# Shifted-patch vision transformer layer with attention and top-k token routing

A Trainium2 kernel in raw Bass, and a series of changes to it. Each change is traced through the code, then its result is given.

The kernel handles 64 images in four tiles of 16, each tile split into two units of three groups of up to 111 tokens. Every engine but SP works through its own share of one common list of pieces, `TURN`, in which up and down belong to the tile before, halo, copy, squares, turn and patch 0 to 2 to the tile after, and the rest to the current tile. Each unit owns three PSUM banks through `bank(u, k)`, while patch, up, down and turn of all tiles alternate on banks 6 and 7 through `spare(n)`. The PE writes the spare banks, ACT reads them for patch, up and turn, and DVE reads them for down. Only semaphores order the engines: those that the pieces of `TURN` raise count `PER` = 24 per tile, so a wait names a tile by `tile.b` and a piece by `US` = 12, `GS` = 4, `UP` = 2 or `TS_` = 3.

## The inputs

The reference program's inputs, by name, type and shape:

~~~text
x: float32 [64, 3, 96, 96]
cls_tok: float32 [1, 1, 192]
L0_tok_ln_gamma: float32 [3840]
L0_tok_ln_beta: float32 [3840]
L0_tok_W: float32 [3840, 192]
L0_tok_b: float32 [192]
L0_attn_W: float32 [1, 192, 576]
L0_ffn_g1: float32 [192]
L0_ffn_b1: float32 [192]
L0_ffn_g2: float32 [192]
L0_ffn_b2: float32 [192]
L0_ffn_Wr: float32 [192]
L0_ffn_br: float32 []
L0_ffn_Wq: float32 [192, 192]
L0_ffn_bq: float32 [192]
L0_ffn_Wk: float32 [192, 192]
L0_ffn_bk: float32 [192]
L0_ffn_Wv: float32 [192, 192]
L0_ffn_bv: float32 [192]
L0_ffn_Wo: float32 [192, 192]
L0_ffn_bo: float32 [192]
L0_ffn_Wm: float32 [192, 192]
L0_ffn_bm: float32 [192]
L0_ffn_W1: float32 [192, 768]
L0_ffn_bf1: float32 [768]
L0_ffn_W2: float32 [768, 192]
L0_ffn_bf2: float32 [192]
~~~

## The kernel

This version passes the check below. Parts that the changes do not touch are left out, as marked.

~~~python
from contextlib import ExitStack
import concourse.bass as bass
from concourse import mybir
F32 = mybir.dt.float32
BF16 = mybir.dt.bfloat16
ALU = mybir.AluOpType
ACT = mybir.ActivationFunctionType
AX_X = mybir.AxisListType.X
B, C, HW = 64, 3, 96
PS = 16
NP = HW // PS
POS = NP * NP + 1
D = 192
DH2 = D // 2
SH = 5
FEAT = PS * PS * SH * C
HEADS, DH = 12, 16
HH = HEADS // 2
F = 768
FC = F // 128
TOPK = max(1, int(round(0.15 * POS)))
EPS = 1e-5
IB = 16
ITERS = B // IB
UNITS = 2
GI = 3
GROUPS = 3
SLOTS = GI * GROUPS
GT = GI * POS
UT = SLOTS * POS
UR = [min(UT, IB * POS - u * UT) for u in range(UNITS)]
SEL = GI * TOPK
USEL = SEL * GROUPS
HS = HH * SEL
XP = NP * IB
ROWS = PS + 2
MAIN = C * PS * PS
EDGE = 2 * C * PS
WIN = MAIN + 2 * EDGE
KW = MAIN // 128
CH = KW + 2
WCOL = D + 2
CHUNK = [128] * KW + [EDGE, EDGE + 1]
PER = 24
GS = PER // (UNITS * GROUPS)
US = PER // UNITS
TJOBS = 16
TS_ = PER // (TJOBS // 2)
UP = US // FC
TURN = """
    sums.0 patch.3 halo.0 copy.0 copy.1 token.0 patch.4 copy.2 copy.3 patch.5 up.0 norm1.0 copy.4 copy.5
    sums.1 up.1 flip1.0 up.2 token.1 uv.0 up.3 norm1.1 flip1.1 score.0 uv.1 score.1 up.4
    weigh.0 up.5 up.6 weigh.1 attend.0 up.7 attend.1 up.8 squares.0
    norm2.0 up.9 up.10 norm2.1 squares.1 flip2.0 up.11 flip2.1 squares.2
    project.0 down.0 project.1 squares.3 router.0 down.1 router.1 squares.4
    rank.0 down.2 rank.1 squares.5 pool.0 down.3 pool.1 down.4
    pick.0 down.5 pick.1 turn.0 turn.1 query.0 turn.2 turn.3 query.1 turn.4 turn.5
    logits.0 turn.6 turn.7 logits.1 turn.8 turn.9 shares.0 turn.10 turn.11 shares.1 turn.12 turn.13
    flip3.0 turn.14 turn.15 flip3.1 context.0 patch.0 context.1 out.0 patch.1 out.1
    scatter.0 patch.2 scatter.1 norm3.0 norm3.1 flip4.0 flip4.1
"""
def plan(before, after):
    order = []
    for item in TURN.split():
        name, k = item.split(".")
        k = int(k)
        if name in ("up", "down"):
            wanted = before
        elif name in ("halo", "copy", "squares", "turn") or (name == "patch" and k < GROUPS):
            wanted = after
        else:
            wanted = True
        if wanted:
            order.append((name, k))
    return order
def prologue():
    order = [("halo", 0)] + [("copy", n) for n in range(NP)] + [("attn", 0), ("qk", 0)]
    for n in range(NP):
        order += ([("shift", n)] if n < SH else []) + [("squares", n)]
    for j in range(CH):
        order += [("turn", 2 * j), ("turn", 2 * j + 1), ("window", j)]
    return order + [("colsum", 0), ("patch", 0), ("rows", 0), ("patch", 1), ("bias", 0), ("patch", 2), ("ready", 0)]
AFTER_LAST = [("up", n) for n in range(UNITS * FC)] + [("down", n) for n in range(UNITS * GROUPS)]
DIAG = 128 + PS
BAND = DIAG + PS * PS
EROW = (C - 1 + C) * PS
ECOL = (2 * C - 1) * PS + PS // 2
ZC = 2 * D + 2
NEG = -1e30
def vit_tower(nc, A, out):
    x_d, cls_d = A["x"], A["cls_tok"]
    with ExitStack() as ctx:
        def sb(name, shape, dt=F32):
            return ctx.enter_context(nc.sbuf_tensor(name, shape, dt))
        def sem(name):
            return ctx.enter_context(nc.semaphore(name))
        ps = ctx.enter_context(nc.psum_tensor("ps", [128, 8, 512], F32))
        ident = sb("ident", [128, 128])
        ones = sb("ones", [128, 128])
        same = sb("same", [GT, GI, POS])
        before = sb("before", [GT, GI, POS])
# ... lines 102 to 122 left out
        tok_bias = sb("tok_bias", [GT, D])
        w_attn = sb("w_attn", [DH2, 2, 3 * D])
        w_qT = sb("w_qT", [DH2, 2, D])
        w_kT = sb("w_kT", [DH2, 2, D])
        w_qk = sb("w_qk", [DH2, 2, D])
        gcol = sb("gcol", [DH2, 4, 2])
        wz = sb("wz", [DH2 + 1, 2, ZC + 2 * D])
        wz_b = sb("wz_b", [1, ZC + 2 * D])
        wo = sb("wo", [DH2 + 1, 2, D])
        w1 = sb("w1", [DH2 + 1, 2, F])
        w1_b = sb("w1_b", [1, F])
        w2 = sb("w2", [128, FC, D])
        w2_flat = w2[:].rearrange("p m d -> p (m d)")
        band = w2_flat[:, 0:BAND]
        band_left, band_right = [w2_flat[:, BAND + k * 256:BAND + (k + 1) * 256] for k in range(2)]
        row_sel = sb("row_sel", [128, 2, EROW + EDGE])
        col_sel = sb("col_sel", [128, 2, ECOL + EDGE])
        bm_all = sb("bm_all", [GT, D])
        bf2_all = sb("bf2_all", [GT, D])
        strips = sb("strips", [XP, C, ROWS, HW])
        wins = sb("wins", [XP, NP, WIN + 1])
        wcnt = sb("wcnt", [XP, WIN])
        winT = sb("winT", [128, CH, UNITS, UT])
        def per_unit(name, shape):
            return [sb(f"{name}{u}", shape) for u in range(UNITS)]
        mom = per_unit("mom", [GT, 6, GROUPS])
        bn = per_unit("bn", [GT, GROUPS, 6])
        mv = per_unit("mv", [GT, GROUPS, 2])
        sc = per_unit("sc", [GT, 16, GROUPS])
        h = per_unit("h", [GT, GROUPS, D])
        e = per_unit("e", [GT, GROUPS, D])
# ... lines 154 to 187 left out
        STORED = 16 * UNITS * GROUPS
        class Tile:
            def __init__(self, eng, i):
                self.eng, self.i, self.b = eng, i, i * PER
            def wait(self, name, n):
                self.eng.wait_ge(s[name], self.b + n)
            def group(self, name, u, g):
                self.wait(name, US * u + GS * (g + 1))
            def unit(self, name, u):
                self.wait(name, US * (u + 1))
            def before(self, name, n=0):
                if self.i is not FIRST:
                    self.wait(name, -n)
        FIRST = 0
        def turns(eng, do):
            def run(i, order):
                for name, k in order:
                    if name in ("up", "down"):
                        tile = i - 1
                    elif name in ("halo", "copy", "squares", "turn") or (name == "patch" and k < GROUPS):
                        tile = i + 1
                    else:
                        tile = i
                    if name in do:
                        do[name](Tile(eng, tile), k)
            run(-1, prologue())
            run(0, plan(False, True))
            with eng.Fori(1, ITERS - 1) as i:
                run(i, plan(True, True))
            run(ITERS - 1, plan(True, False))
            run(ITERS, AFTER_LAST)
        def bank(u, k):
            return ps[:, 3 * u + k, :]
        def spare(n):
            return ps[:, 6 + n % 2, :]
        def win_src(j, half):
            return spare(half)[0:CHUNK[j], 0:3 * XP].rearrange("p (w h b) -> p b h w", w=3, h=NP)
        def win_dst(j, half):
            v = winT[0:CHUNK[j], j].rearrange("p u t -> p (u t)")[:, 0:IB * POS].rearrange("p (b q) -> p b q", q=POS)[:, :, 1:]
            return v.rearrange("p b (h w) -> p b h w", w=NP)[:, :, :, 3 * half:3 * half + 3]
        def v_bank(u, g):
            return bank(u, 1)[0:GT, g * D:(g + 1) * D] if g < 2 else bank(u, 2)[0:GT, 0:D]
        def o_bank(u, g):
            return bank(u, 0)[0:GT, g * D:(g + 1) * D] if g < 2 else bank(u, 1)[0:GT, 0:D]
        def pool_bank(u, g, n=D + 1, o=0):
            return bank(u, 0)[0:GT, g * 256 + o:g * 256 + n] if g < 2 else bank(u, 1)[0:GT, o:n]
        def x_bank(u, g):
            return bank(u, 0)[0:GT, g * 256:g * 256 + D] if g < 2 else bank(u, 1)[0:GT, 0:D]
        def real(u, g):
            return min(GT, UR[u] - GT * g)
        tok_rows = A["L0_tok_W"].rearrange("(a p f) d -> p a f d", a=2, f=SH * C)
        OFF = [0, 1, -1, PS, -PS]
# ... lines 240 to 243 left out
        def chunked(name):
            return A[name].rearrange("(c p) n -> p c n", c=2)
        def row(name):
            return A[name].rearrange("(a n) -> a n", a=1)
# ... lines 248 to 262 left out
        def _(sp):
            sp.wait_ge(s["strips_zero"], 1)
            def load_images(i):
                for y in range(NP):
                    r0, r1 = max(0, PS * y - 1), min(HW, PS * y + PS + 1)
                    o = r0 - (PS * y - 1)
                    sp.dma_start(strips[IB * y:IB * (y + 1), :, o:o + r1 - r0, :],
                                 x_d[bass.ds(i * IB, IB), :, r0:r1, :]).then_inc(s["x_in"], 16)
# ... lines 271 to 274 left out
            for k in range(SH):
                sp.dma_start(w_raw[:, :, C * k:C * (k + 1)], tok_rows[:, :, C * k:C * (k + 1)]).then_inc(s[f"d_tok{k}"], 16)
            sp.wait_ge(s["biases_zero"], 1)
            for dst, src in small:
# ... lines 279 to 282 left out
            with sp.Fori(0, ITERS - 1) as i:
                t = Tile(sp, i)
                t.wait("main_copied", PER)
                t.wait("edge_copied", PER)
                load_images(i + 1)
            with sp.Fori(0, ITERS) as i:
                t = Tile(sp, i)
                for u in range(UNITS):
                    for g in range(GROUPS):
                        t.group("fin_done", u, g)
                        sp.dma_start(out_rows[bass.ds(i * (IB * POS) + (u * UT + g * GT), real(u, g)), :],
                                     base[u][0:real(u, g), g, :]).then_inc(s["out_done"], 16)
            sp.wait_ge(s["out_done"], ITERS * STORED)
        @block.gpsimd
        def _(pool):
            g = nc.gpsimd
            done = [0]
            def step(ins):
                done[0] += 1
                ins.then_inc(s["c_pool"], 1)
                pool.wait_ge(s["c_pool"], done[0])
            step(g.memset(strips[:, :, 0, :], 0.0))
            g.memset(strips[:, :, ROWS - 1, :], 0.0).then_inc(s["strips_zero"], 1)
            def select(view, src, pattern, base, cm, op, fill=0.0):
                step(g.affine_select(out=view, in_=src, compare_op=op, fill=fill, base=base,
                                     pattern=pattern, channel_multiplier=cm))
            def blocks(view, step_, width, n, inner):
                step(g.memset(view, 1.0))
                select(view, view, [[-step_, n], *[[0, k] for k in inner]], 0, 1, ALU.is_ge)
                select(view, view, [[step_, n], *[[0, k] for k in inner]], width - 1, -1, ALU.is_ge)
            step(g.memset(px_sel[:], 1.0))
            select(px_sel[:, 0, :], px_sel[:, 0, :], [[-PS, 8]], -(PS - 1), 1, ALU.not_equal)
            select(px_sel[:, 1, :], px_sel[:, 1, :], [[-PS, 8]], 0, 1, ALU.not_equal)
            step(g.memset(band, 0.0))
            select(band, band, [[-1, BAND]], DIAG, 1, ALU.not_equal, 1.0)
            step(g.memset(ident[:], 0.0))
            select(ident[:], ident[:], [[-1, 128]], 0, 1, ALU.not_equal, 1.0)
            step(g.memset(row_sel[:], 0.0))
            step(g.memset(col_sel[:], 0.0))
            for side in range(2):
                view = row_sel[:, side, EROW:EROW + PS]
                select(view, view, [[-1, PS]], -side * (128 - PS), 1, ALU.not_equal, 1.0)
                view = col_sel[:, side, ECOL:ECOL + PS // 2]
                select(view, view, [[-PS, PS // 2]], -side * (PS - 1), 1, ALU.not_equal, 1.0)
            g.memset(minus_half[:], -0.5).then_inc(s["shifts_ready"], 1)
            w5 = wins[:, :, MAIN:WIN].rearrange("p w (k a c x) -> p w k a c x", k=2, a=2, c=C)
            st5 = strips[:].rearrange("p c y (w x) -> p c y w x", x=PS)
            def halo(t, _):
                pool.wait_ge(s["x_in"], (t.i + 1) * (16 * NP))
                if t.i is FIRST:
                    pool.wait_ge(s["pads_zero"], 4)
                t.before("tr_a")
                t.before("tr_d")
                for a in range(2):
                    src = st5[:, :, a * (ROWS - 1), :, :].rearrange("p c w x -> p w c x")
                    g.tensor_copy(w5[:, :, 0, a, :, :], src).then_inc(s["edge_copied"], PER // 4)
                for a in range(2):
                    x0 = PS - 1 if a == 0 else PS
                    src = strips[:, :, 1:PS + 1, x0:x0 + PS * (NP - 2) + 1:PS].rearrange("p c y w -> p w c y")
                    g.tensor_copy(w5[:, 1 - a:NP - a, 1, a, :, :], src).then_inc(s["edge_copied"], PER // 4)
            def rsqrt(t, u, src, dst, name, ready):
                t.unit(name, u)
                g.tensor_tensor(dst, src, minus_half[0:GT, 0:GROUPS], ALU.pow).then_inc(s[ready], US)
            def sums(t, u):
                rsqrt(t, u, mom[u][:, 3, :], mom[u][:, 4, :], "m_veps", "rp_ready")
            def token(t, u):
                rsqrt(t, u, sc[u][:, 0, :], sc[u][:, 1, :], "v1_ready", "r1_ready")
            def attend(t, u):
                t.unit("v2_ready", u)
                t.unit("v2b_ready", u)
                g.tensor_tensor(sc[u][:, 4:6, :], sc[u][:, 2:4, :],
                                minus_half[0:GT, 0:1].broadcast_to((GT, 2 * GROUPS)).rearrange("p (a g) -> p a g", a=2),
                                ALU.pow).then_inc(s["r2_ready"], US)
            def pool_(t, u):
                t.unit("mix1", u)
                g.tensor_tensor(tmp[u][:, :, 0:D], tmp[u][:, :, 0:D], proj[u][:, :, D:2 * D], ALU.add).then_inc(s["mix2"], US)
            def shares(t, u):
                t.unit("l_rcp", u)
                g.tensor_tensor(pr[u][:], pr[u][:], lsc[u][:, 3, :].rearrange("p (x a) -> p x a", a=1)
                                .broadcast_to((HS, 2 * GROUPS, GT)), ALU.mult).then_inc(s["pr_done"], US)
            def scatter(t, u):
                rsqrt(t, u, sc[u][:, 6, :], sc[u][:, 7, :], "v3_ready", "r3_ready")
                if t.i is not FIRST:
                    pool.wait_ge(s["out_done"], t.i * STORED)
                g.tensor_tensor(base[u][:], h[u][:], hid[u][:], ALU.add).then_inc(s["base1"], US)
                t.unit("base1", u)
# ... lines 369 to 399 left out
        def _(act):
            a_ = nc.scalar
            def copy(dst, src, name, n, scale=1.0):
                a_.activation(dst, src, ACT.Copy, scale=scale).then_inc(s[name], n)
            def copy_window(t, w):
                if w == 0:
                    act.wait_ge(s["x_in"], (t.i + 1) * (16 * NP))
                    t.before("tr_a")
                    t.before("tr_d")
                copy(wins[:, w, 0:MAIN].rearrange("p (c y x) -> p c y x", c=C, y=PS),
                     strips[:, :, 1:PS + 1, PS * w:PS * (w + 1)], "main_copied", GS)
            def squares(t, w):
                if w == 0:
                    t.wait("edge_copied", PER)
                t.wait("main_copied", GS * (w + 1))
                if w > 0:
# ... lines 416 to 419 left out
            def window(t, j):
                if j in (3, 7):
                    t_ = j // 2
                    act.wait_ge(s["window_mm"], j + 1)
                    n = 128 if j < KW else EDGE
                    copy(w_eff[0:n, j - 1:j + 1, 0:D], ps[0:n, t_, 0:2 * D].rearrange("p (c n) -> p c n", c=2), "window_a", 1)
            def turn(t, n):
                j, half = n // 2, n % 2
                t.wait("tr_d" if half else "tr_a", TS_ * (j + 1))
                if n == 0:
                    t.before("tok_mm")
                copy(win_dst(j, half), win_src(j, half), "ev_d" if half else "ev_a", TS_)
            def patch(t, n):
                u, g = divmod(n, GROUPS)
                t.group("tok_mm", u, g)
                if n == 0:
                    t.before("h_done")
                copy(raw[u][:, g, :], spare(n)[0:GT, 0:WCOL], "raw_ev", GS)
            def flip1(t, u):
                t.wait("eT_mm", US * u + US // 2)
                copy(eT[u][0:DH2, 0, :], bank(u, 0)[0:DH2, 0:UT], "eT_a", US)
            def uv(t, u):
                for m in range(2):
                    t.wait("u_mm", US * u + US // 2 * (m + 1))
                    copy(uT[u][:, m, :], bank(u, 2 - 2 * m)[0:DH2, 0:UT], "u_ev", US // 2)
            def score(t, u):
                t.unit("s_nb", u)
                for g in range(GROUPS):
                    a_.activation(at[u][:, g, :], bank(u, 0)[0:GT, g * GT:(g + 1) * GT], ACT.Exp, bias=sc[u][:, 9, g:g + 1],
                                  scale=D ** -0.5, accum_out=sc[u][:, 10, g:g + 1]).then_inc(s["at_exp"], GS)
            def weigh(t, u):
                t.unit("at_sum", u)
                for g in range(GROUPS):
                    t.group("v_mm", u, max(g, 1))
                    copy(vs[u][:, g, 0:D], v_bank(u, g), "v_ev", GS, sc[u][:, 11, g:g + 1])
            def flip2(t, u):
                t.wait("zT_mm", US * u + US // 2)
                copy(eT[u][0:DH2, 0, :], bank(u, 2)[0:DH2, 0:UT], "zT_a", US)
# ... lines 458 to 466 left out
            def router(t, u):
                t.unit("score", u)
                for g in range(GROUPS):
                    copy(sy[u][:, g, :], proj[u][:, g, D:2 * D + 1], "sy_done", GS, sc[u][:, 13, g:g + 1])
            def pick_(t, u):
                t.unit("zs_mm", u)
                copy(zselT[u][0:DH2], bank(u, 2)[0:DH2, 0:128].rearrange("p (c n) -> p c n", c=2)[:, :, 0:USEL], "zs_ev", US)
                copy(pickT[u][:], bank(u, 2)[0:USEL, 128:128 + UT], "pT_ev", US)
# ... lines 475 to 481 left out
            def flip3(t, u):
                t.wait("prT_mm", US * u + US // 2)
                copy(prT[u][:, 0, :], bank(u, 0)[0:GT, 0:GROUPS * HS], "prT_a", US)
            def out_(t, u):
                t.unit("ao_mm", u)
                copy(ao[u][:], bank(u, 2)[0:USEL, 0:D], "ao_ev", US)
            def flip4(t, u):
                t.wait("z2T_mm", US * u + US // 2)
                copy(z2T[u][0:DH2, 0, :], bank(u, 2)[0:DH2, 0:UT], "z2T_a", US)
            def up(t, k):
                u, m = divmod(k, FC)
                t.wait("up_mm", US * u + UP * (m + 1))
                if k == 0:
                    t.before("dn_mm")
                a_.activation(gelu_t[u][:, m, :], spare(m)[:, 0:UR[u]], ACT.Gelu).then_inc(s["gelu_done"], UP)
            def ready(t, _):
                act.wait_ge(s["weights_ready"], 1)
# ... lines 499 to 501 left out
        def _(dve):
            v = nc.vector
            done = [0]
            def step(ins):
                done[0] += 1
                ins.then_inc(s["c_dve"], 1)
                dve.wait_ge(s["c_dve"], done[0])
# ... lines 509 to 534 left out
            def attn(t, _):
                for k, dst in ((0, w_qT), (1, w_kT)):
                    dve.wait_ge(s["attn_mm"], 1 + k)
                    v.tensor_copy(dst[:], ps[0:DH2, k, 0:2 * D].rearrange("p (c n) -> p c n", c=2)).then_inc(s["attn_ev"], 1)
            def qk(t, _):
                dve.wait_ge(s["qk_mm"], 1)
                v.tensor_copy(w_qk[:], ps[0:DH2, 2, 0:2 * D].rearrange("p (c n) -> p c n", c=2)).then_inc(s["qk_ev"], 1)
            def shift(t, k):
                dve.wait_ge(s["beta_mm"], k + 1)
                view = w_raw[:, :, C * k:C * (k + 1)]
                gam = gb_raw[:, 0, :, C * k:C * (k + 1)].rearrange("p a (f n) -> p a f n", n=1).broadcast_to((128, 2, C, D))
                v.tensor_tensor(view, view, gam, ALU.mult).then_inc(s["gamma_done"], 1)
# ... lines 547 to 555 left out
            def colsum_(t, _):
                dve.wait_ge(s["colsum_mm"], 1)
                v.tensor_copy(colsum[:], ps[0:GT, 5, 0:D]).then_inc(s["colsum_ev"], 1)
                dve.wait_ge(s["d_small"], 16 * len(small))
                v.tensor_tensor(rows1[:, 1, :], ps[0:1, 5, 256:256 + D], rows1[:, 1, :], ALU.add).then_inc(s["token_bias"], 1)
# ... lines 561 to 569 left out
            def bias(t, _):
                dve.wait_ge(s["bias_mm"], 1)
                v.tensor_copy(tok_bias[:], ps[0:GT, 4, 0:D]).then_inc(s["weights_ready"], 1)
            def ready(t, _):
                dve.wait_ge(s["weights_ready"], 1)
                dve.wait_ge(s["consts_done"], 1)
            def squares(t, w):
                t.wait("cnt_ready", GS * (w + 1))
                if t.i is FIRST and w == 0:
                    dve.wait_ge(s["counts_done"], 5)
                v.tensor_tensor_reduce(wcnt[:], wcnt[:], counts[:], 1.0, 0.0, ALU.mult, ALU.add,
                                       wins[:, w, WIN:WIN + 1]).then_inc(s["cnt_used"], GS)
# ... lines 582 to 603 left out
            def normalise(u, src, r, name):
                for g in range(GROUPS):
                    v.tensor_scalar(e[u][:, g, :], src[u][:, g, :], mv[u][:, g, 0:1], sc[u][:, r, g:g + 1],
                                    ALU.subtract, ALU.mult).then_inc(s[name], GS)
# ... lines 608 to 622 left out
            def norm1(t, u):
                t.unit("r1_ready", u)
                normalise(u, h, 1, "e_done")
            def flip1(t, u):
                t.unit("eT_mm", u)
                v.tensor_copy(eT[u][0:DH2, 1, :], bank(u, 1)[0:DH2, 0:UT]).then_inc(s["eT_d"], US)
            def score(t, u):
                t.unit("s_mm", u)
                v.tensor_reduce(sc[u][:, 8, :], bank(u, 0)[0:GT, 0:UT].rearrange("p (g q) -> p g q", g=GROUPS), AX_X,
                                ALU.max).then_inc(s["s_max"], US)
                t.unit("s_max", u)
                v.tensor_scalar(sc[u][:, 9, :], sc[u][:, 8, :], -(D ** -0.5), None, ALU.mult).then_inc(s["s_nb"], US)
            def weigh(t, u):
                t.unit("at_exp", u)
                v.reciprocal(sc[u][:, 11, :], sc[u][:, 10, :]).then_inc(s["at_sum"], US)
            def attend(t, u):
                for g in range(GROUPS):
                    t.group("o_mm", u, max(g, 1))
                    v.tensor_tensor(h[u][:, g, :], h[u][:, g, :], o_bank(u, g), ALU.add).then_inc(s["h2_done"], GS)
                stats(t, u, h, "h2_done", "bn2", "bn2_agg",
                      [("v2_ready", 2, 1.0, EPS), ("v2b_ready", 3, 1.0 + EPS, EPS * EPS)])
            def norm2(t, u):
                t.unit("r2_ready", u)
                normalise(u, h, 5, "z_done")
            def flip2(t, u):
                t.unit("zT_mm", u)
                v.tensor_copy(eT[u][0:DH2, 1, :], bank(u, 1)[0:DH2, 0:UT]).then_inc(s["zT_d"], US)
                for g in range(GROUPS):
                    v.tensor_scalar(hid[u][:, g, :], h[u][:, g, :], mv[u][:, g, 0:1], sc[u][:, 4, g:g + 1],
                                    ALU.subtract, ALU.mult).then_inc(s["hid_done"], GS)
            def router(t, u):
                q = sc[u]
                t.unit("sg_exp", u)
                v.tensor_scalar(q[:, 14, :], q[:, 12, :], 1.0, None, ALU.add).then_inc(s["sg_add"], US)
                t.unit("sg_add", u)
                v.reciprocal(q[:, 13, :], q[:, 14, :]).then_inc(s["score"], US)
# ... lines 659 to 678 left out
            def pool_(t, u):
# ... lines 680 to 688 left out
                for g in range(GROUPS):
                    v.scalar_tensor_tensor(out=tmp[u][:, g, 0:D], in0=pool_bank(u, g, D), scalar=q[:, 8, g:g + 1], in1=bm_all[:],
                                           op0=ALU.mult, op1=ALU.add).then_inc(s["mix1"], GS)
            def query(t, u):
                t.unit("q_mm", u)
                for c in range(2):
                    src = bank(u, 2)[0:DH2, 64 * c:64 * c + USEL].rearrange("p (g a j) -> p g a j", g=GROUPS, a=1)
                    v.tensor_tensor(qblk[u][:, c].rearrange("p g (h j) -> p g h j", h=HH),
                                    src.broadcast_to((DH2, GROUPS, HH, SEL)),
                                    head_mask[:].rearrange("p (a h) j -> p a h j", a=1).broadcast_to((DH2, GROUPS, HH, SEL)),
                                    ALU.mult).then_inc(s["qb_done"], US // 2)
            def logits(t, u):
                q = lsc[u]
                t.unit("l_mm", u)
# ... lines 703 to 706 left out
                v.tensor_scalar(q[:, 1, :], q[:, 0, :], -(DH ** -0.5), None, ALU.mult).then_inc(s["l_nb"], US)
            def shares(t, u):
                t.unit("l_exp", u)
                v.reciprocal(lsc[u][:, 3, :], lsc[u][:, 2, :]).then_inc(s["l_rcp"], US)
                t.unit("mix2", u)
                t.unit("not_sel", u)
                t.unit("hid_done", u)
                for g in range(GROUPS):
                    v.scalar_tensor_tensor(out=hid[u][:, g, :], in0=tmp[u][:, g, 0:D], scalar=mom[u][:, 5, g:g + 1],
                                           in1=hid[u][:, g, :], op0=ALU.mult, op1=ALU.add).then_inc(s["mix3"], GS)
            def flip3(t, u):
                t.unit("prT_mm", u)
                v.tensor_copy(prT[u][:, 1, :], bank(u, 1)[0:GT, 0:GROUPS * HS]).then_inc(s["prT_d"], US)
            def context(t, u):
                t.unit("c_mm", u)
                v.tensor_tensor(ctm[u].rearrange("p (c g n) -> p c g n", c=2, g=GROUPS),
# ... lines 723 to 726 left out
                v.tensor_reduce(ctxT[u][0:DH2].rearrange("p c (g j) -> p (c g) j", g=GROUPS),
                                ctm[u].rearrange("p (x h j) -> p x j h", h=HH, j=SEL), AX_X, ALU.add).then_inc(s["ctx_done"], US)
            def scatter(t, u):
                for g in range(GROUPS):
                    t.group("x_mm", u, max(g, 1))
                    t.group("mix3", u, g)
                    v.tensor_tensor(hid[u][:, g, :], hid[u][:, g, :], x_bank(u, g), ALU.add).then_inc(s["hh_done"], GS)
                stats(t, u, hid, "hh_done", "bn3", "bn3_agg", [("v3_ready", 6, 1.0, EPS)])
            def norm3(t, u):
                t.unit("r3_ready", u)
                normalise(u, hid, 7, "z2_done")
            def flip4(t, u):
                t.unit("z2T_mm", u)
                v.tensor_copy(z2T[u][0:DH2, 1, :], bank(u, 1)[0:DH2, 0:UT]).then_inc(s["z2T_d"], US)
            def down(t, k):
                u, g = divmod(k, GROUPS)
                n = real(u, g)
                t.group("dn_mm", u, g)
                t.unit("base2", u)
                v.tensor_tensor(base[u][0:n, g, :], spare(k)[0:n, 0:D], base[u][0:n, g, :], ALU.add).then_inc(s["fin_done"], GS)
            turns(dve, dict(attn=attn, qk=qk, shift=shift, window=window, colsum=colsum_, rows=rows, bias=bias, ready=ready,
                            squares=squares, sums=sums, token=token, norm1=norm1, flip1=flip1, score=score, weigh=weigh,
# ... lines 749 to 752 left out
        def _(pe):
            t = nc.tensor
            def attn(tile, _):
                pe.wait_ge(s["shifts_ready"], 1)
                pe.wait_ge(s["d_attn"], 16)
                for k in range(2):
                    for c in range(2):
# ... lines 760 to 763 left out
            def qk(tile, _):
                pe.wait_ge(s["attn_ev"], 2)
                for m in range(2):
                    for c in range(2):
# ... lines 768 to 770 left out
            def shift(tile, k):
                if k == 0:
                    pe.wait_ge(s["d_gb"], 32)
                pe.wait_ge(s[f"d_tok{k}"], 16)
                for f in range(C * k, C * (k + 1)):
                    for a in range(2):
# ... lines 777 to 790 left out
            def window(tile, j):
                if j == 0:
                    pe.wait_ge(s["gamma_done"], SH)
                    pe.wait_ge(s["bands_done"], 2)
                    pe.wait_ge(s["qk_ev"], 1)
                    for a in range(2):
                        mats = [m for k in range(SH) for _, m in moves(k, a)]
# ... lines 798 to 801 left out
                if j < KW:
                    c, a = divmod(j, 2)
                    terms = [(m, w_raw[:, half, C * k + c, :]) for k in range(SH) for half, m in moves(k, a)]
                else:
                    o = o[0:EDGE]
                    terms = []
                    for q, side, k, first, stp in edges:
                        if q != j - KW:
                            continue
                        for c in range(C):
                            at_ = side * (EDGE // 2) + c * PS
                            if q == 1:
                                for half in range(2):
                                    lo = ECOL - at_ - half * (PS // 2)
                                    terms.append((col_sel[:, side, lo:lo + EDGE], w_raw[:, half, C * k + c, :]))
                            else:
                                lo = EROW - at_
                                terms.append((row_sel[:, side, lo:lo + EDGE], w_raw[:, side, C * k + c, :]))
                for n, (m, w) in enumerate(terms):
                    last = t.matmul(o, m, w, start=(n == 0), stop=(n == len(terms) - 1))
                last.then_inc(s["window_mm"], 1)
            def colsum_(tile, _):
                pe.wait_ge(s["window_a"], 2)
                pe.wait_ge(s["window_d"], 2)
                pe.wait_ge(s["count_ev"], 1)
                for j in range(CH):
                    n = min(CHUNK[j], 128) if j < KW else EDGE
                    last = t.matmul(ps[0:GT, 5, 0:D], ones[0:n, 0:GT], w_eff[0:n, j, 0:D], start=(j == 0), stop=(j == CH - 1))
                last.then_inc(s["colsum_mm"], 1)
            def rows(tile, _):
                pe.wait_ge(s["d_small"], 16 * len(small))
                for j, (src, k, lo, hi) in enumerate(((wz, 1, 0, ZC), (wz, 1, ZC, ZC + 2 * D), (w1, 3, 0, 384), (w1, 3, 384, 768))):
                    for c in range(2):
                        last = t.matmul(ps[0:1, j, 0:hi - lo], gcol[:, k, c:c + 1], src[0:DH2, c, lo:hi], start=(c == 0), stop=(c == 1))
                last.then_inc(s["rows_mm"], 1)
            def bias(tile, _):
                pe.wait_ge(s["token_bias"], 1)
                pe.wait_ge(s["consts_done"], 1)
                for j in range(2):
                    last = t.matmul(ps[0:GT, 4, 0:D], cls_rows[:, j, :], rows1[:, j, :], start=(j == 0), stop=(j == 1))
                last.then_inc(s["bias_mm"], 1)
            def ready(tile, _):
                pe.wait_ge(s["weights_ready"], 1)
                pe.wait_ge(s["d_big"], 16)
            def to_columns(tile, u, src, done, name, banks):
                for c in range(2):
# ... lines 848 to 851 left out
                                           src[u][:, g, c * DH2:(c + 1) * DH2], ident[0:GT, 0:GT])
                    last.then_inc(s[name], US // 2)
            def turn(tile, n):
                j, half = n // 2, n % 2
                if n == 0:
                    tile.wait("main_copied", PER)
                    tile.wait("edge_copied", PER)
                if j == CH - 1:
                    tile.wait("cnt_used", PER)
                if j > 0:
                    tile.wait("ev_d" if half else "ev_a", TS_ * j)
                elif tile.i is not FIRST:
                    if type(tile.i) is int and tile.i == 1:
                        tile.wait("raw_ev", half * GS - GS)
                    else:
                        pe.wait_ge(s["fin_done"], tile.b - 2 * PER + PER + half * GS - GS)
                for w in range(3):
                    last = t.transpose(spare(half)[0:CHUNK[j], w * XP:(w + 1) * XP],
                                       wins[:, 3 * half + w, sum(CHUNK[:j]):sum(CHUNK[:j + 1])], ident[0:XP, 0:XP])
                last.then_inc(s["tr_d" if half else "tr_a"], TS_)
            def patch(tile, n):
                u, g = divmod(n, GROUPS)
                if n == 0:
                    tile.wait("ev_a", PER)
                    tile.wait("ev_d", PER)
                if tile.i is FIRST and n == 0:
                    pe.wait_ge(s["pads_zero"], 4)
                if n >= 2:
                    tile.wait("raw_ev", GS * (n - 1))
                for j in range(CH):
                    last = t.matmul(spare(n)[0:GT, 0:WCOL], winT[0:CHUNK[j], j, u, g * GT:(g + 1) * GT],
                                    w_eff[0:CHUNK[j], j, :], start=(j == 0), stop=(j == CH - 1))
                last.then_inc(s["tok_mm"], GS)
            def flip1(tile, u):
                to_columns(tile, u, e, "e_done", "eT_mm", (0, 1))
            def uv(tile, u):
                tile.unit("eT_a", u)
                tile.unit("eT_d", u)
                for m in range(2):
                    for c in range(2):
                        last = t.matmul(bank(u, 2 - 2 * m)[0:DH2, 0:UT], w_qk[:, c, m * DH2:(m + 1) * DH2], eT[u][0:DH2, c, :],
                                        start=(c == 0), stop=(c == 1))
                    last.then_inc(s["u_mm"], US // 2)
                for g in range(GROUPS - 1):
                    value(tile, u, g)
            def value(tile, u, g):
                for c in range(2):
                    last = t.matmul(v_bank(u, g), eT[u][0:DH2, c, g * GT:(g + 1) * GT], w_attn[:, c, 2 * D:3 * D],
                                    start=(c == 0), stop=(c == 1))
                last.then_inc(s["v_mm"], GS)
            def score(tile, u):
                tile.unit("u_ev", u)
                for g in range(GROUPS):
# ... lines 905 to 911 left out
                value(tile, u, GROUPS - 1)
            def attend(tile, u):
                for g in range(GROUPS):
                    tile.group("v_ev", u, g)
                    t.matmul(o_bank(u, g), at[u][:, g, :], vs[u][:, g, 0:D], start=True, stop=True).then_inc(s["o_mm"], GS)
            def flip2(tile, u):
                to_columns(tile, u, e, "z_done", "zT_mm", (2, 1))
            def project(tile, u):
                tile.unit("zT_a", u)
                tile.unit("zT_d", u)
# ... lines 922 to 926 left out
                for m in range(2):
# ... lines 928 to 930 left out
                    t.matmul(o, wz[:, 0, cols], eT[u][:, 0, :], start=True, stop=False)
                    t.matmul(o, wz[0:DH2, 1, cols], eT[u][0:DH2, 1, :], start=False, stop=True).then_inc(s["k_mm"], US // 2)
            def rank(tile, u):
                tile.unit("score", u)
                tile.unit("p_ev", u)
# ... lines 936 to 939 left out
            def pool_(tile, u):
                tile.unit("k_ev", u)
                for g in range(GROUPS):
                    tile.group("sy_done", u, g)
                    last = t.matmul(pool_bank(u, g), same[:].rearrange("p i q -> p (i q)"), sy[u][:, g, :], start=True, stop=True)
                last.then_inc(s["pool_mm"], US)
            def pick_(tile, u):
# ... lines 947 to 955 left out
                last.then_inc(s["zs_mm"], US)
            def query(tile, u):
                tile.unit("zs_ev", u)
                tile.unit("pT_ev", u)
# ... lines 960 to 964 left out
                last.then_inc(s["q_mm"], US)
            def logits(tile, u):
                tile.unit("qb_done", u)
                for c in range(2):
# ... lines 969 to 973 left out
                last.then_inc(s["l_mm"], US)
            def flip3(tile, u):
                tile.unit("pr_done", u)
                for c in range(2):
# ... lines 978 to 980 left out
                    last.then_inc(s["prT_mm"], US // 2)
            def context(tile, u):
                tile.unit("prT_a", u)
                tile.unit("prT_d", u)
# ... lines 985 to 989 left out
            def out_(tile, u):
                tile.unit("ctx_done", u)
                t.matmul(bank(u, 2)[0:USEL, 0:D], ctxT[u][:, 0, :], wo[:, 0, :], start=True, stop=False)
                t.matmul(bank(u, 2)[0:USEL, 0:D], ctxT[u][0:DH2, 1, :], wo[0:DH2, 1, :], start=False, stop=True)\
                    .then_inc(s["ao_mm"], US)
            def scatter(tile, u):
                tile.unit("ao_ev", u)
                for g in range(GROUPS):
                    t.matmul(x_bank(u, g), pickT[u][:, g * GT:(g + 1) * GT], ao[u][:], start=True, stop=True)\
                        .then_inc(s["x_mm"], GS)
            def flip4(tile, u):
                to_columns(tile, u, e, "z2_done", "z2T_mm", (2, 1))
            def up(tile, k):
                u, m = divmod(k, FC)
                if m == 0:
                    tile.unit("z2T_a", u)
                    tile.unit("z2T_d", u)
                if k >= 2:
                    tile.wait("gelu_done", UP * (k - 1))
                elif type(tile.i) is int and tile.i == ITERS - 1:
                    pe.wait_ge(s["fin_done"], tile.b + k * GS - GS)
                else:
                    pe.wait_ge(s["raw_ev"], tile.b + 2 * PER + k * GS - GS)
                o = spare(m)[:, 0:UR[u]]
                t.matmul(o, w1[:, 0, m * 128:(m + 1) * 128], z2T[u][:, 0, 0:UR[u]], start=True, stop=False)
                t.matmul(o, w1[0:DH2, 1, m * 128:(m + 1) * 128], z2T[u][0:DH2, 1, 0:UR[u]], start=False, stop=True)\
                    .then_inc(s["up_mm"], UP)
            def down(tile, k):
                u, g = divmod(k, GROUPS)
                n = real(u, g)
                if k == 0:
                    tile.wait("gelu_done", PER)
                if k >= 2:
                    tile.wait("fin_done", GS * (k - 1))
                for m in range(FC):
                    last = t.matmul(spare(k)[0:n, 0:D], gelu_t[u][:, m, g * GT:g * GT + n], w2[:, m, :],
                                    start=(m == 0), stop=(m == FC - 1))
                last.then_inc(s["dn_mm"], GS)
            turns(pe, dict(attn=attn, qk=qk, shift=shift, window=window, colsum=colsum_, rows=rows, bias=bias, ready=ready, turn=turn, patch=patch, flip1=flip1, uv=uv, score=score, attend=attend, flip2=flip2, project=project,
                           rank=rank, pool=pool_, pick=pick_, query=query, logits=logits, flip3=flip3, context=context,
                           out=out_, scatter=scatter, flip4=flip4, up=up, down=down))
_INS = ['x', 'cls_tok', 'L0_tok_ln_gamma', 'L0_tok_ln_beta', 'L0_tok_W', 'L0_tok_b', 'L0_attn_W', 'L0_ffn_g1', 'L0_ffn_b1',
        'L0_ffn_g2', 'L0_ffn_b2', 'L0_ffn_Wr', 'L0_ffn_br', 'L0_ffn_Wq', 'L0_ffn_bq', 'L0_ffn_Wk', 'L0_ffn_bk', 'L0_ffn_Wv',
        'L0_ffn_bv', 'L0_ffn_Wo', 'L0_ffn_bo', 'L0_ffn_Wm', 'L0_ffn_bm', 'L0_ffn_W1', 'L0_ffn_bf1', 'L0_ffn_W2', 'L0_ffn_bf2']
def kernel(**inputs):
    import numpy as _np
    import concourse.bacc as _bacc
    from concourse import mybir as _mybir
# ... lines 1038 to 1040 left out
    for name in _INS:
# ... lines 1042 to 1045 left out
        args[name] = nc.dram_tensor(f"in_{name}_dram", a.shape, _mybir.dt.from_np(a.dtype), kind="ExternalInput").ap()
    out = nc.dram_tensor("out_0_dram", (B, POS, D), _mybir.dt.float32, kind="ExternalOutput").ap()
# ... lines 1048 to 1051 left out
~~~

## The check

Each version is built for the chip and then run in the instruction-level simulator with its race detector on. The run must end, and the outputs must be finite and agree with the reference within bounds. A version can fail by a data race (a PSUM bank conflict among them), a semaphore race, a deadlock, NaN or inf, wrong values, a read of memory that it has not written, or a refusal by the build. The simulator fills memory that was never written with NaN and refuses most reads of bytes that still belong to an earlier tile.

## Change 1, to the kernel above

~~~diff
--- before.py
+++ after.py
@@ -48,16 +48,15 @@
 TS_ = PER // (TJOBS // 2)
 UP = US // FC
 TURN = """
-    sums.0 patch.3 halo.0 copy.0 copy.1 token.0 patch.4 copy.2 copy.3 patch.5 up.0 norm1.0 copy.4 copy.5
-    sums.1 up.1 flip1.0 up.2 token.1 uv.0 up.3 norm1.1 flip1.1 score.0 uv.1 score.1 up.4
-    weigh.0 up.5 up.6 weigh.1 attend.0 up.7 attend.1 up.8 squares.0
-    norm2.0 up.9 up.10 norm2.1 squares.1 flip2.0 up.11 flip2.1 squares.2
-    project.0 down.0 project.1 squares.3 router.0 down.1 router.1 squares.4
-    rank.0 down.2 rank.1 squares.5 pool.0 down.3 pool.1 down.4
-    pick.0 down.5 pick.1 turn.0 turn.1 query.0 turn.2 turn.3 query.1 turn.4 turn.5
-    logits.0 turn.6 turn.7 logits.1 turn.8 turn.9 shares.0 turn.10 turn.11 shares.1 turn.12 turn.13
-    flip3.0 turn.14 turn.15 flip3.1 context.0 patch.0 context.1 out.0 patch.1 out.1
-    scatter.0 patch.2 scatter.1 norm3.0 norm3.1 flip4.0 flip4.1
+    sums.0 patch.3 halo.0 copy.0 token.0 patch.4 copy.1 norm1.0 patch.5 copy.2
+    sums.1 up.0 flip1.0 up.1 token.1 uv.0 up.2 norm1.1 up.3 flip1.1 score.0 uv.1 weigh.0 up.4
+    score.1 copy.3 attend.0 up.5 weigh.1 up.6 up.7 attend.1 copy.4 norm2.0 up.8 up.9 up.10 copy.5 flip2.0 squares.0 up.11
+    project.0 norm2.1 router.0 flip2.1 squares.1 project.1 router.1 squares.2
+    rank.0 turn.0 turn.1 pool.0 rank.1 squares.3 turn.2 turn.3 pool.1 turn.4 turn.5
+    pick.0 squares.4 turn.6 turn.7 pick.1 query.0 turn.8 turn.9 logits.0 query.1 squares.5 turn.10 turn.11
+    logits.1 turn.12 turn.13 shares.0 turn.14 turn.15 flip3.0 down.0 context.0 shares.1 down.1 flip3.1 down.2
+    out.0 context.1 scatter.0 down.3 out.1 down.4
+    scatter.1 down.5 norm3.0 patch.0 flip4.0 patch.1 norm3.1 flip4.1 patch.2
 """
 def plan(before, after):
     order = []
@@ -864,7 +863,7 @@
                     if type(tile.i) is int and tile.i == 1:
                         tile.wait("raw_ev", half * GS - GS)
                     else:
-                        pe.wait_ge(s["fin_done"], tile.b - 2 * PER + PER + half * GS - GS)
+                        pe.wait_ge(s["gelu_done"], tile.b - PER + half * UP - UP)
                 for w in range(3):
                     last = t.transpose(spare(half)[0:CHUNK[j], w * XP:(w + 1) * XP],
                                        wins[:, 3 * half + w, sum(CHUNK[:j]):sum(CHUNK[:j + 1])], ident[0:XP, 0:XP])
@@ -1019,6 +1018,8 @@
                 n = real(u, g)
                 if k == 0:
                     tile.wait("gelu_done", PER)
+                if k < 2 and not (type(tile.i) is int and tile.i >= ITERS - 2):
+                    pe.wait_ge(s["ev_d" if k else "ev_a"], tile.b + 3 * PER)
                 if k >= 2:
                     tile.wait("fin_done", GS * (k - 1))
                 for m in range(FC):
~~~

The change reorders TURN so that turn runs before down, makes the first turn pair wait on gelu_done, and makes the first two down pieces wait on ev_a and ev_d. Two things are to be checked: whether patch 0 and 1 write each spare bank only after DVE's down has read it, and whether down 0 and 1 write only after ACT has copied out the last transposes.

`spare(n)` is `ps[:, 6 + n % 2, :]`, so down.4 and patch.0 share bank 6, and down.5 and patch.1 share bank 7. In the new order down.4 and down.5 of tile i-1 stand before patch.0 and patch.1 of tile i+1, with no turn between. On the PE, down.5 waits `tile.wait("fin_done", GS * (k - 1))`, 16 of that tile's 24, which covers DVE's additions through down.3; down.4's addition makes it 20. patch.0 waits only `ev_a` and `ev_d`, which down.0 and down.1 already required. scatter.1, between down.4 and down.5, waits `ao_ev`, an ACT count from out.1. At i = 1, patch.0 of tile 2 can write bank 6 while DVE reads down.4 of tile 0.

The added wait asks for `tile.b + 3 * PER`, (i+2)·24, which tile i+1's eight copies per half reach. Runs 3 and 4 list no turn, so skipping tiles 2 and 3 is safe. This place holds.

The Trainium skill's page "PSUM — Partial Sum Buffer" makes two engines in one bank and quadrant at once an error, so the first place is a race.

Verdict: it fails with a data race.

Result: the version failed with a data race.

~~~text
PsumBankConflict: PSUM bank conflict (core 0): DVE READ(ps) and the earlier PE WRITE(ps) both use PSUM bank 6, partitions 0-31, and nothing orders them: the earlier instruction is PE instruction #815 and engine DVE is only synchronized with PE instructions through #805. Two engines may not access one 2048-byte PSUM bank within the same 32-partition quadrant at the same time, reads included and whether or not their bytes overlap (here partitions 0-110 on PE and 0-110 on DVE): the bank is one single-ported RAM per partition and the hardware does not arbitrate. On trn2 the NEFF runs to completion and NRT reports TRAINIUM_NC_ERROR_TYPE_PSUM_COLLISION (NRT_EXEC_COMPLETED_WITH_ERR, code 1004), a colliding read can return corrupted data and a colliding Activation or DVE write is mostly dropped; measured for every pairing of a PE write, an Activation read or write and a DVE read or write in one block, clean across quadrants and across banks. Order the two with a semaphore wait, or put them on different banks. (neuron-cc's scheduler fences such pairs, in a pass concourse does not run; Tile serializes the accesses to each PSUM bank.)
[cut]
~~~

## Change 2, to the kernel above

~~~diff
--- before.py
+++ after.py
@@ -878,6 +878,8 @@
                     pe.wait_ge(s["pads_zero"], 4)
                 if n >= 2:
                     tile.wait("raw_ev", GS * (n - 1))
+                elif tile.i is not FIRST and not (type(tile.i) is int and tile.i == 1):
+                    pe.wait_ge(s["fin_done"], tile.b - PER + n * GS - GS)
                 for j in range(CH):
                     last = t.matmul(spare(n)[0:GT, 0:WCOL], winT[0:CHUNK[j], j, u, g * GT:(g + 1) * GT],
                                     w_eff[0:CHUNK[j], j, :], start=(j == 0), stop=(j == CH - 1))
~~~

The change makes patch 0 and 1 on the PE wait on fin_done for every tile except the first two. Two things are to be checked: whether the fin_done threshold is always reached by down additions that stand earlier in the shared order, and whether tiles 0 and 1, which skip the wait, find both spare banks already read.

Each down addition raises `fin_done` by 4, so the six of tile i-1 bring it to i·24. For patch of tile i+1 the new line asks for i·24 - 4 at n = 0, which is down.4 in bank 6, and i·24 at n = 1, which is down.5 in bank 7. For tile 2 that is 20 and 24, for tile 3 it is 44 and 48. In `TURN`, down.5 stands before turn.0, and turn.0 and turn.1 of the same tile already wait `tile.b - 2 * PER + PER + half * GS - GS`, the same two numbers. The PE has passed both before it meets patch.0, so no circle can form.

Tile 0's first patches run in `run(-1, prologue())` and tile 1's in `run(0, plan(False, True))`. Neither list holds up or down, so no addition of down has touched the banks. There patch 0 waits `ev_a` and `ev_d` at `PER`, ACT's copies of all 16 turns from both banks. Tile 1's first turn pair waits `raw_ev` 20 and 24, ACT's copies of tile 0's patch.4 and patch.5. Both banks are read.

Verdict: it passes the check.

Result: the version passed the check.

## Change 3, on top of change 2

~~~diff
--- before.py
+++ after.py
@@ -48,16 +48,15 @@
 TS_ = PER // (TJOBS // 2)
 UP = US // FC
 TURN = """
-    sums.0 patch.3 halo.0 copy.0 copy.1 token.0 patch.4 copy.2 copy.3 patch.5 up.0 norm1.0 copy.4 copy.5
-    sums.1 up.1 flip1.0 up.2 token.1 uv.0 up.3 norm1.1 flip1.1 score.0 uv.1 score.1 up.4
-    weigh.0 up.5 up.6 weigh.1 attend.0 up.7 attend.1 up.8 squares.0
-    norm2.0 up.9 up.10 norm2.1 squares.1 flip2.0 up.11 flip2.1 squares.2
-    project.0 down.0 project.1 squares.3 router.0 down.1 router.1 squares.4
-    rank.0 down.2 rank.1 squares.5 pool.0 down.3 pool.1 down.4
-    pick.0 down.5 pick.1 turn.0 turn.1 query.0 turn.2 turn.3 query.1 turn.4 turn.5
-    logits.0 turn.6 turn.7 logits.1 turn.8 turn.9 shares.0 turn.10 turn.11 shares.1 turn.12 turn.13
-    flip3.0 turn.14 turn.15 flip3.1 context.0 patch.0 context.1 out.0 patch.1 out.1
-    scatter.0 patch.2 scatter.1 norm3.0 norm3.1 flip4.0 flip4.1
+    sums.0 patch.3 halo.0 copy.0 token.0 patch.4 copy.1 norm1.0 patch.5 copy.2
+    sums.1 up.0 flip1.0 up.1 token.1 uv.0 up.2 norm1.1 up.3 flip1.1 score.0 uv.1 weigh.0 up.4
+    score.1 copy.3 attend.0 up.5 weigh.1 up.6 up.7 attend.1 copy.4 norm2.0 up.8 up.9 up.10 copy.5 flip2.0 squares.0 up.11
+    project.0 norm2.1 router.0 flip2.1 squares.1 project.1 router.1 squares.2
+    rank.0 turn.0 turn.1 pool.0 rank.1 squares.3 turn.2 turn.3 pool.1 turn.4 turn.5
+    pick.0 squares.4 turn.6 turn.7 pick.1 query.0 turn.8 turn.9 logits.0 query.1 squares.5 turn.10 turn.11
+    logits.1 turn.12 turn.13 shares.0 turn.14 turn.15 flip3.0 down.0 context.0 shares.1 down.1 flip3.1 down.2
+    out.0 context.1 scatter.0 down.3 out.1 down.4
+    scatter.1 down.5 norm3.0 patch.0 flip4.0 patch.1 norm3.1 flip4.1 patch.2
 """
 def plan(before, after):
     order = []
@@ -864,7 +863,7 @@
                     if type(tile.i) is int and tile.i == 1:
                         tile.wait("raw_ev", half * GS - GS)
                     else:
-                        pe.wait_ge(s["fin_done"], tile.b - 2 * PER + PER + half * GS - GS)
+                        pe.wait_ge(s["gelu_done"], tile.b - PER + half * UP - UP)
                 for w in range(3):
                     last = t.transpose(spare(half)[0:CHUNK[j], w * XP:(w + 1) * XP],
                                        wins[:, 3 * half + w, sum(CHUNK[:j]):sum(CHUNK[:j + 1])], ident[0:XP, 0:XP])
@@ -1021,6 +1020,8 @@
                 n = real(u, g)
                 if k == 0:
                     tile.wait("gelu_done", PER)
+                if k < 2 and not (type(tile.i) is int and tile.i >= ITERS - 2):
+                    pe.wait_ge(s["ev_d" if k else "ev_a"], tile.b + 3 * PER)
                 if k >= 2:
                     tile.wait("fin_done", GS * (k - 1))
                 for m in range(FC):
~~~

The change reorders TURN so that turn runs before down, with turn's first wait moved to gelu_done and new ev_a and ev_d waits in down. Two things are to be checked: whether every handover of a spare bank among up, turn, down and patch waits for its last reader, and whether scatter's out_done wait on GPSIMD can be met with down.5 listed after scatter.0.

In the loop the spare banks pass from patch.3–5 of tile i to up, turn, down and patch.0–2. up.0 and up.1 wait `raw_ev` (i+1)·24 - 4 and (i+1)·24, reached by patch.4 and patch.5. turn.0 and turn.1 wait `gelu_done` i·24 - 2 and i·24, reached by up.10 and up.11. down.0 and down.1 wait `ev_a` and `ev_d` at (i+2)·24, all eight copies per half. patch.0 and patch.1 wait `fin_done` i·24 - 4 and i·24, reached by down.4 and down.5. Run 0 has no up or down, its turn waits `raw_ev` 20 and 24, and its patch.0 waits `ev_a` and `ev_d` at `PER`. Run 3 has no turn, and down.0 waits `gelu_done` at `PER`. In run 4 up.0 and up.1 wait `fin_done` 68 and 72, the reads of tile 2's down.4 and down.5. Every handover waits for its last reader.

scatter.0 waits `out_done` at `t.i * STORED`, the stores of tile i-1, which need down.5. Only GPSIMD's queue stands there. DVE's `down` waits `dn_mm` and `base2` of tile i-1, whose scatter lies one run back. PE's out.1 and scatter.1 wait `ctx_done` and `ao_ev`, DVE's scatter `x_mm` and `mix3`. norm3.0, which needs `r3_ready`, follows down.5, so the stores come.

Verdict: it passes the check.

Result: the version passed the check.

## Change 4, to the kernel above

~~~diff
--- before.py
+++ after.py
@@ -47,31 +47,35 @@
 TJOBS = 16
 TS_ = PER // (TJOBS // 2)
 UP = US // FC
-TURN = """
-    sums.0 patch.3 halo.0 copy.0 copy.1 token.0 patch.4 copy.2 copy.3 patch.5 up.0 norm1.0 copy.4 copy.5
-    sums.1 up.1 flip1.0 up.2 token.1 uv.0 up.3 norm1.1 flip1.1 score.0 uv.1 score.1 up.4
-    weigh.0 up.5 up.6 weigh.1 attend.0 up.7 attend.1 up.8 squares.0
-    norm2.0 up.9 up.10 norm2.1 squares.1 flip2.0 up.11 flip2.1 squares.2
-    project.0 down.0 project.1 squares.3 router.0 down.1 router.1 squares.4
-    rank.0 down.2 rank.1 squares.5 pool.0 down.3 pool.1 down.4
-    pick.0 down.5 pick.1 turn.0 turn.1 query.0 turn.2 turn.3 query.1 turn.4 turn.5
-    logits.0 turn.6 turn.7 logits.1 turn.8 turn.9 shares.0 turn.10 turn.11 shares.1 turn.12 turn.13
-    flip3.0 turn.14 turn.15 flip3.1 context.0 patch.0 context.1 out.0 patch.1 out.1
-    scatter.0 patch.2 scatter.1 norm3.0 norm3.1 flip4.0 flip4.1
-"""
 def plan(before, after):
     order = []
-    for item in TURN.split():
-        name, k = item.split(".")
-        k = int(k)
-        if name in ("up", "down"):
-            wanted = before
-        elif name in ("halo", "copy", "squares", "turn") or (name == "patch" and k < GROUPS):
-            wanted = after
-        else:
-            wanted = True
-        if wanted:
-            order.append((name, k))
+    def stages(names, fill=()):
+        fill = [list(f) for f in fill]
+        for name in names.split():
+            for u in range(UNITS):
+                order.append((name, u))
+                if fill:
+                    order.extend(p for p in fill.pop(0) if (before if p[0] in ("up", "down") else after))
+    def pieces(name, *ks):
+        return [(name, k) for k in ks]
+    up = [pieces("up", 2 * n, 2 * n + 1) for n in range(FC)]
+    down = [pieces("down", n) for n in range(UNITS * GROUPS)]
+    turn = [pieces("turn", n) for n in range(TJOBS)]
+    patch = [pieces("patch", n) for n in range(UNITS * GROUPS)]
+    stages("sums token", [pieces("halo", 0) + up[0], up[1], up[2], up[3]])
+    stages("norm1")
+    stages("flip1", [up[4], up[5]])
+    stages("uv score", [[], [], down[0], down[1]])
+    stages("weigh attend", [[], [], pieces("copy", 0, 1, 2) + down[2], pieces("copy", 3, 4, 5) + down[3]])
+    stages("norm2 flip2", [[], [], down[4] + pieces("squares", 0), down[5] + pieces("squares", 1)])
+    stages("project router", [turn[0] + turn[1], turn[2] + turn[3], pieces("squares", 2), pieces("squares", 3)])
+    stages("rank pool", [turn[4] + turn[5], turn[6] + turn[7] + pieces("squares", 4), turn[8], turn[9] + pieces("squares", 5)])
+    stages("pick query", [turn[10] + turn[11], turn[12] + turn[13], turn[14], turn[15]])
+    stages("logits", [patch[0], patch[1]])
+    stages("shares flip3", [[], [], patch[2], []])
+    stages("context out", [patch[3], [], patch[4], []])
+    stages("scatter", [patch[5], []])
+    stages("norm3 flip4")
     return order
 def prologue():
     order = [("halo", 0)] + [("copy", n) for n in range(NP)] + [("attn", 0), ("qk", 0)]
@@ -79,11 +83,13 @@
         order += ([("shift", n)] if n < SH else []) + [("squares", n)]
     for j in range(CH):
         order += [("turn", 2 * j), ("turn", 2 * j + 1), ("window", j)]
-    return order + [("colsum", 0), ("patch", 0), ("rows", 0), ("patch", 1), ("bias", 0), ("patch", 2), ("ready", 0)]
+    order += [("colsum", 0)] + [("patch", n) for n in range(2)] + [("rows", 0)]
+    order += [("patch", n) for n in range(2, 4)] + [("bias", 0)] + [("patch", n) for n in range(4, UNITS * GROUPS)]
+    return order + [("ready", 0)]
 AFTER_LAST = [("up", n) for n in range(UNITS * FC)] + [("down", n) for n in range(UNITS * GROUPS)]
 DIAG = 128 + PS
 BAND = DIAG + PS * PS
-EROW = (C - 1 + C) * PS
+EROW = 2 * PS
 ECOL = (2 * C - 1) * PS + PS // 2
 ZC = 2 * D + 2
 NEG = -1e30
@@ -135,7 +141,7 @@
         w2_flat = w2[:].rearrange("p m d -> p (m d)")
         band = w2_flat[:, 0:BAND]
         band_left, band_right = [w2_flat[:, BAND + k * 256:BAND + (k + 1) * 256] for k in range(2)]
-        row_sel = sb("row_sel", [128, 2, EROW + EDGE])
+        row_sel = w2_flat[:, BAND + 512:BAND + 512 + EROW + EDGE]
         col_sel = sb("col_sel", [128, 2, ECOL + EDGE])
         bm_all = sb("bm_all", [GT, D])
         bf2_all = sb("bf2_all", [GT, D])
@@ -204,7 +210,7 @@
                 for name, k in order:
                     if name in ("up", "down"):
                         tile = i - 1
-                    elif name in ("halo", "copy", "squares", "turn") or (name == "patch" and k < GROUPS):
+                    elif name in ("halo", "copy", "squares", "turn", "patch"):
                         tile = i + 1
                     else:
                         tile = i
@@ -317,11 +323,10 @@
             select(band, band, [[-1, BAND]], DIAG, 1, ALU.not_equal, 1.0)
             step(g.memset(ident[:], 0.0))
             select(ident[:], ident[:], [[-1, 128]], 0, 1, ALU.not_equal, 1.0)
-            step(g.memset(row_sel[:], 0.0))
+            step(g.memset(row_sel, 0.0))
+            select(row_sel[:, EROW:EROW + PS], row_sel[:, EROW:EROW + PS], [[-1, PS]], PS - 128, 1, ALU.not_equal, 1.0)
             step(g.memset(col_sel[:], 0.0))
             for side in range(2):
-                view = row_sel[:, side, EROW:EROW + PS]
-                select(view, view, [[-1, PS]], -side * (128 - PS), 1, ALU.not_equal, 1.0)
                 view = col_sel[:, side, ECOL:ECOL + PS // 2]
                 select(view, view, [[-PS, PS // 2]], -side * (PS - 1), 1, ALU.not_equal, 1.0)
             g.memset(minus_half[:], -0.5).then_inc(s["shifts_ready"], 1)
@@ -814,9 +819,11 @@
                                 for half in range(2):
                                     lo = ECOL - at_ - half * (PS // 2)
                                     terms.append((col_sel[:, side, lo:lo + EDGE], w_raw[:, half, C * k + c, :]))
+                            elif side == 0:
+                                terms.append((band[0:PS, DIAG - at_:DIAG - at_ + EDGE], w_raw[0:PS, 0, C * k + c, :]))
                             else:
-                                lo = EROW - at_
-                                terms.append((row_sel[:, side, lo:lo + EDGE], w_raw[:, side, C * k + c, :]))
+                                lo = EROW - (at_ - EDGE // 2)
+                                terms.append((row_sel[96:, lo:lo + EDGE], w_raw[96:, 1, C * k + c, :]))
                 for n, (m, w) in enumerate(terms):
                     last = t.matmul(o, m, w, start=(n == 0), stop=(n == len(terms) - 1))
                 last.then_inc(s["window_mm"], 1)
~~~

The change generates the order in plan, runs all patch pieces one tile ahead, and moves a one-sided row_sel into w2_flat. Two things are to be checked: whether the row_sel slice that window takes for side 1 puts its ones in the output rows given by at_, and whether the load of w2 starts only after the last window matmul has read row_sel and band.

The select with base `PS - 128` puts ones at row_sel[112 + x, EROW + x], and `EROW` is 32. For side 1 `at_` is 48 + 16c, so `lo = EROW - (at_ - EDGE // 2)` is 32 - 16c, and the ones sit in slice column 16c + x. That column is the output row, where `at_` asks for 48 + 16c + x. They land 48 rows too early, a fault that shows only in output values.

The new row_sel takes columns 912 to 1039 of `w2_flat`, past `band` and its two neighbours and inside 1152. The load of w2 is not printed, and it does not decide.

What is met first lies in the same terms. `band[0:PS, ...]` is stationary on partitions 0–15 and `row_sel[96:, ...]` on 96–127, two row tiles of the array. Both feed the same `o[0:EDGE]`, 192 columns in bank 3, with no wait inside `enumerate(terms)`. The Trainium skill's page "PSUM — Partial Sum Buffer" says that writes from different row tiles of one tiling mode into one bank and quadrant at the same time collide. Window 6 of the prologue races before any output is compared.

Verdict: it fails with a data race.

Result: the version failed with a data race.

~~~text
PsumBankConflict: PSUM bank conflict (core 0): PE WRITE(ps) and the earlier PE WRITE(ps) both use PSUM bank 3, partitions 0-31, and nothing orders them: the earlier instruction is PE instruction #143 and engine PE is only synchronized with PE instructions through #127. PSUM collision: two Tensor Engine matmuls from different row tiles (stationary operands at SBUF partitions 0 and 96, tiling mode 32x128) write the same PSUM bank quadrant (partitions 0-95 and 0-95) without ordering. The PE array runs different row tiles of one tiling mode concurrently; on trn2 this is NRT error 1004 (PSUM_COLLISION) at 4 or more fp32 columns per matmul and silently wrong sums at 1-2 columns. Order the two with a semaphore wait, or put them on different banks. (neuron-cc's scheduler fences such pairs, in a pass concourse does not run; Tile serializes the accesses to each PSUM bank.)
[cut]
~~~

## Change 5, on top of change 2

~~~diff
--- before.py
+++ after.py
@@ -864,7 +864,7 @@
                     if type(tile.i) is int and tile.i == 1:
                         tile.wait("raw_ev", half * GS - GS)
                     else:
-                        pe.wait_ge(s["fin_done"], tile.b - 2 * PER + PER + half * GS - GS)
+                        pe.wait_ge(s["gelu_done"], tile.b - PER + half * UP - UP)
                 for w in range(3):
                     last = t.transpose(spare(half)[0:CHUNK[j], w * XP:(w + 1) * XP],
                                        wins[:, 3 * half + w, sum(CHUNK[:j]):sum(CHUNK[:j + 1])], ident[0:XP, 0:XP])
~~~

The change replaces the fin_done wait of the first two turn pieces with a gelu_done wait, leaving the order of the pieces alone. Two things are to be checked: whether turn 0 and 1 write each spare bank only after DVE's down has read its last sum there, and whether the gelu_done threshold names up.10 and up.11 of the tile two before.

down.4 of tile i-1 fills bank 6 and down.5 bank 7, and turn.0 and turn.1 of tile i+1 are the next pieces to write those banks. DVE's `down` reads each sum and raises `fin_done` by 4. On the PE, down.5 has waited `GS * (k - 1)`, 16 of tile i-1's 24, which covers the reads through down.3; down.4's read makes 20 and down.5's 24. turn.0 now waits `main_copied`, `edge_copied` and `gelu_done`. The first two count copies into `wins` by ACT and GPSIMD, the third ACT's reads of up. None counts a DVE read. The PE's pick.0 and pick.1, in between, add none: DVE's functions go from `pool_` to `query`, and pool.1 stands before down.4. The `fin_done` wait in patch comes only after all 16 turns.

For tile 2 the new threshold is 48 - 24 - 2 = 22 for half 0 and 24 for half 1. up.10 of tile 0 brings `gelu_done` to 22 and up.11 to 24, so it names the intended pieces. But down.0 has already waited for 24, so the wait is met on arrival.

In the first pass of the loop turn.0 can therefore write bank 6 while DVE reads down.4's sum, and turn.1 stands the same way to down.5 in bank 7.

Verdict: it fails with a data race.

Result: the version failed with a data race.

~~~text
PsumBankConflict: PSUM bank conflict (core 0): PE WRITE(ps) and the earlier DVE READ(ps) both use PSUM bank 6, partitions 0-31, and nothing orders them: the earlier instruction is DVE instruction #397 and engine PE is only synchronized with DVE instructions through #389. Two engines may not access one 2048-byte PSUM bank within the same 32-partition quadrant at the same time, reads included and whether or not their bytes overlap (here partitions 0-110 on DVE and 0-127 on PE): the bank is one single-ported RAM per partition and the hardware does not arbitrate. On trn2 the NEFF runs to completion and NRT reports TRAINIUM_NC_ERROR_TYPE_PSUM_COLLISION (NRT_EXEC_COMPLETED_WITH_ERR, code 1004), a colliding read can return corrupted data and a colliding Activation or DVE write is mostly dropped; measured for every pairing of a PE write, an Activation read or write and a DVE read or write in one block, clean across quadrants and across banks. Order the two with a semaphore wait, or put them on different banks. (neuron-cc's scheduler fences such pairs, in a pass concourse does not run; Tile serializes the accesses to each PSUM bank.)
[cut]
~~~

## Change 6, on top of change 3

~~~diff
--- before.py
+++ after.py
@@ -50,13 +50,13 @@
 TURN = """
     sums.0 patch.3 halo.0 copy.0 token.0 patch.4 copy.1 norm1.0 patch.5 copy.2
     sums.1 up.0 flip1.0 up.1 token.1 uv.0 up.2 norm1.1 up.3 flip1.1 score.0 uv.1 weigh.0 up.4
-    score.1 copy.3 attend.0 up.5 weigh.1 up.6 up.7 attend.1 copy.4 norm2.0 up.8 up.9 up.10 copy.5 flip2.0 squares.0 up.11
-    project.0 norm2.1 router.0 flip2.1 squares.1 project.1 router.1 squares.2
-    rank.0 turn.0 turn.1 pool.0 rank.1 squares.3 turn.2 turn.3 pool.1 turn.4 turn.5
-    pick.0 squares.4 turn.6 turn.7 pick.1 query.0 turn.8 turn.9 logits.0 query.1 squares.5 turn.10 turn.11
-    logits.1 turn.12 turn.13 shares.0 turn.14 turn.15 flip3.0 down.0 context.0 shares.1 down.1 flip3.1 down.2
-    out.0 context.1 scatter.0 down.3 out.1 down.4
-    scatter.1 down.5 norm3.0 patch.0 flip4.0 patch.1 norm3.1 flip4.1 patch.2
+    score.1 copy.3 attend.0 up.5 weigh.1 up.6 up.7 attend.1 copy.4 norm2.0 up.8 up.9 up.10 flip2.0 up.11 squares.0 down.0
+    project.0 norm2.1 router.0 flip2.1 squares.1 project.1 router.1 copy.5 squares.2
+    rank.0 pool.0 down.1 rank.1 squares.3 pool.1 down.2
+    pick.0 squares.4 turn.0 turn.1 query.0 pick.1 turn.2 turn.3 logits.0 query.1 squares.5 turn.4 turn.5
+    logits.1 down.3 shares.0 down.4 flip3.0 turn.6 turn.7 context.0 shares.1 down.5 flip3.1 turn.8 turn.9
+    out.0 turn.10 turn.11 context.1 scatter.0 turn.12 turn.13 out.1 turn.14 turn.15
+    patch.0 scatter.1 norm3.0 patch.1 flip4.0 patch.2 norm3.1 flip4.1
 """
 def plan(before, after):
     order = []
@@ -877,8 +877,6 @@
                     pe.wait_ge(s["pads_zero"], 4)
                 if n >= 2:
                     tile.wait("raw_ev", GS * (n - 1))
-                elif tile.i is not FIRST and not (type(tile.i) is int and tile.i == 1):
-                    pe.wait_ge(s["fin_done"], tile.b - PER + n * GS - GS)
                 for j in range(CH):
                     last = t.matmul(spare(n)[0:GT, 0:WCOL], winT[0:CHUNK[j], j, u, g * GT:(g + 1) * GT],
                                     w_eff[0:CHUNK[j], j, :], start=(j == 0), stop=(j == CH - 1))
@@ -1020,8 +1018,6 @@
                 n = real(u, g)
                 if k == 0:
                     tile.wait("gelu_done", PER)
-                if k < 2 and not (type(tile.i) is int and tile.i >= ITERS - 2):
-                    pe.wait_ge(s["ev_d" if k else "ev_a"], tile.b + 3 * PER)
                 if k >= 2:
                     tile.wait("fin_done", GS * (k - 1))
                 for m in range(FC):
~~~

The change interleaves down with turn in TURN and removes the fin_done wait from patch and the ev_a and ev_d waits from down. Two things are to be checked: whether each turn transpose writes its spare bank only after DVE's down has read the sum before it, and whether each down that follows a turn writes only after ACT has copied that bank out.

The list now runs down.0, down.1, down.2, then turn.0 to turn.5. down.1 leaves its sum in bank 7 and down.2 in bank 6; turn.0 writes bank 6 and turn.1 bank 7. On the PE, down.2 waits `fin_done` 4 above the tile's base, which is DVE's read of down.0 alone. The read of down.1 makes 8, that of down.2 makes 12. For tile 2, turn.0 and turn.1 wait `gelu_done` 22 and 24, which down.0 of tile 0 already required. A count of 8 is first asked for at down.3, after turn.5. So turn.1 can write bank 7 before DVE has read down.1. turn.0 stands the same way to down.2, but DVE takes its list in order and meets the foreign write at down.1 first.

The second place fails too, later in the list. down.3 follows turn.5 in bank 7 and waits only `fin_done`; ACT's copy of turn.5 makes `ev_d` 9, and turn.7 is the first to ask for that. down.4 after turn.4 and down.5 after turn.7 lack the ACT wait likewise.

Verdict: it fails with a data race.

Result: the version failed with a data race.

~~~text
PsumBankConflict: PSUM bank conflict (core 0): DVE READ(ps) and the earlier PE WRITE(ps) both use PSUM bank 7, partitions 0-31, and nothing orders them: the earlier instruction is PE instruction #679 and engine DVE is only synchronized with PE instructions through #652. Two engines may not access one 2048-byte PSUM bank within the same 32-partition quadrant at the same time, reads included and whether or not their bytes overlap (here partitions 0-127 on PE and 0-110 on DVE): the bank is one single-ported RAM per partition and the hardware does not arbitrate. On trn2 the NEFF runs to completion and NRT reports TRAINIUM_NC_ERROR_TYPE_PSUM_COLLISION (NRT_EXEC_COMPLETED_WITH_ERR, code 1004), a colliding read can return corrupted data and a colliding Activation or DVE write is mostly dropped; measured for every pairing of a PE write, an Activation read or write and a DVE read or write in one block, clean across quadrants and across banks. Order the two with a semaphore wait, or put them on different banks. (neuron-cc's scheduler fences such pairs, in a pass concourse does not run; Tile serializes the accesses to each PSUM bank.)
[cut]
~~~
